# A change to a kernel

A Trainium2 kernel in raw Bass. Each change is traced through the code before it is run; then its result is given, and at the end why.

## The inputs

From the reference program:

~~~python
kernel_name = 'mk_xattn_ffn_d4_seqx_r8_ff7ce0'
~~~

The reference program's inputs, by name, type and shape:

~~~text
x: float32 [32, 64, 128]
ctx_1024: float32 [32, 64, 128]
fside_Bx16xSxS2_0: float32 [32, 16, 64, 64]
fside_SxS2_0: float32 [64, 64]
mask_BxSxS2_bf1: bool [32, 64, 64]
mask_BxS2_bf0: bool [32, 64]
L0_xattn_Wq: float32 [128, 128]
L0_xattn_bq: float32 [128]
L0_xattn_Wk: float32 [128, 128]
L0_xattn_bk: float32 [128]
L0_xattn_Wv: float32 [128, 128]
L0_xattn_bv: float32 [128]
L0_xattn_Wo: float32 [128, 128]
L0_xattn_bo: float32 [128]
L0_ffn_Wr: float32 [128, 8]
L0_ffn_br: float32 [8]
L0_ffn_W1: float32 [8, 128, 512]
L0_ffn_W2: float32 [8, 512, 128]
L1_xattn_W: float32 [128, 256]
L1_xattn_b: float32 [128]
L1_ffn_fast_b: float32 [16, 16]
L1_ffn_w_fc: float32 [512, 128]
L1_ffn_w_proj: float32 [128, 512]
L1_ffn_u: float32 [512, 16]
L1_ffn_v: float32 [16, 128]
L1_ffn_gate: float32 []
L2_xattn_Wq: float32 [128, 128]
L2_xattn_Wkv: float32 [128, 256]
L2_xattn_Wo: float32 [128, 128]
L2_xattn_rel_bias: float32 [32, 16]
L2_ffn_U1: float32 [128, 32]
L2_ffn_V1: float32 [32, 512]
L2_ffn_b1: float32 [512]
L2_ffn_U2: float32 [512, 32]
L2_ffn_V2: float32 [32, 128]
L2_ffn_b2: float32 [128]
L3_xattn_Wq: float32 [128, 128]
L3_xattn_bq: float32 [128]
L3_xattn_Wk: float32 [128, 128]
L3_xattn_bk: float32 [128]
L3_xattn_Wv: float32 [128, 128]
L3_xattn_bv: float32 [128]
L3_xattn_Wo: float32 [128, 128]
L3_xattn_bo: float32 [128]
L3_ffn_gate_w: float32 [8, 128]
L3_ffn_wg: float32 [8, 128, 176]
L3_ffn_wu: float32 [8, 128, 176]
L3_ffn_wd: float32 [8, 176, 128]
L3_ffn_swg: float32 [128, 352]
L3_ffn_swu: float32 [128, 352]
L3_ffn_swd: float32 [352, 128]
~~~

## The kernel

This version passes the check below. Parts that the changes do not touch are left out, as marked.

~~~python
from contextlib import ExitStack
import numpy as np
import concourse.bass as bass
from concourse import mybir
ALU = mybir.AluOpType
ACT = mybir.ActivationFunctionType
AX_X = mybir.AxisListType.X
F32 = mybir.dt.float32
F16 = mybir.dt.float16
U8 = mybir.dt.uint8
U32 = mybir.dt.uint32
ds = bass.ds
P = 128
B, S, D = 32, 64, 128
H, DH = 16, 8
TILES = B * S // P
CH = 2 * P
GR = 4 * P
GROUPS = TILES // 4
FF = 512
FT = FF // P
E = 8
MI = 176
MC = 88
EPS = 1e-5
QK_SCALE = float(DH) ** -0.5
NEG = -1e9
SATURATED = 16.635532
BUCKETS = 32
REL = 2 * S - 1
# ... lines 31 to 36 stand in the diff
PHASES = [0, "moe0", "lin1", "ffn1", 2, "ffn2", 3, "moe3"]
def bass_transformer(nc, A, K, out):
    ctx = ExitStack()
    with ctx:
        def sb(name, shape, dt=F32):
            return ctx.enter_context(nc.sbuf_tensor(name, shape, dt))
        def sem(name):
            return ctx.enter_context(nc.semaphore(name))
# ... lines 45 to 50 left out
        place_tab = sb("place_tab", [P, 2 * TILES + 1], U32)
        before = sb("before", [P, P])
        ones = sb("ones", [P, P])
        rel_onehot = sb("rel_onehot", [BUCKETS, REL + 1])
        minus_half = sb("minus_half", [P, 4])
        x = sb("x", [P, TILES * D])
        ctxT = sb("ctxT", [P, B * S])
        tok_in = sb("tok_in", [P, TILES * D])
# ... lines 59 to 72 left out
        br0 = sb("br0", [P, E])
# ... lines 74 to 112 left out
        mask_words = sb("mask_words", [P, TILES, S // 4], U32)
        pad_words = sb("pad_words", [P, TILES, S // 4], U32)
        cap0 = sb("cap0", [P, TILES * S])
        add3 = sb("add3", [P, TILES * S])
# ... lines 117 to 132 left out
        pay = sb("pay", [P, TILES, 2, ROW])
        pay_row = pay[:, :, :, :].rearrange("p t c r -> p (t c r)")
# ... lines 135 to 139 left out
        cat = [sb(f"cat{n}", [P, 2, P]) for n in range(2)]
        catT = sb("catT", [P, P])
        xnF = sb("xnF", [P, 4, D])
        lnF = sb("lnF", [P, GR])
        stF = sb("stF", [P, 4, 6])
        mvF = sb("mvF", [P, 4, 2])
# ... lines 146 to 163 stand in the diff
        nblk = sb("nblk", [P, E])
        cumb = sb("cumb", [P, E])
        cmp8 = sb("cmp8", [P, 40, E])
        blkf = sb("blkf", [P, 2, 40])
        blk = sb("blk", [P, 2, 40], U32)
        xin = [work[:, n * (ROW + D):n * (ROW + D) + ROW] for n in range(NX)]
# ... lines 170 to 176 left out
        psO = ctx.enter_context(nc.psum_tensor("psO", [P, 512], F32))
        psL = ctx.enter_context(nc.psum_tensor("psL", [P, 512], F32))
        psQ = ctx.enter_context(nc.psum_tensor("psQ", [P, 512], F32))
        psC = ctx.enter_context(nc.psum_tensor("psC", [P, 512], F32))
        rel_dram = nc.dram_tensor("rel_scratch", (H, S, P), F32).ap()
        batch_dram = nc.dram_tensor("batch_scratch", (B, D), F32).ap()
        dispatched = nc.dram_tensor("dispatched", (E * REGION + P, ROW), F32).ap()
        results = nc.dram_tensor("results", (2 * TOK, D), F32).ap()
        r_rt = sem("r_rt")
        r_e = sem("r_e")
        r_cnt = sem("r_cnt")
        r_oh = sem("r_oh")
        r_dup = sem("r_dup")
        r_top = sem("r_top")
        r_slot = sem("r_slot")
        r_sent = sem("r_sent")
        r_tab = sem("r_tab")
        r_tail = sem("r_tail")
        pad_ready = sem("pad_ready")
# ... lines 196 to 219 left out
        dve_prep = sem("dve_prep")
# ... lines 221 to 255 left out
        f_stat = sem("f_stat")
        f_rstd = sem("f_rstd")
        f_xn = sem("f_xn")
        f_lnp = sem("f_lnp")
        f_ln = sem("f_ln")
        f_xb = sem("f_xb")
        f_bn = sem("f_bn")
        f_x = sem("f_x")
# ... lines 264 to 274 left out
        KIND = {"moe0": "moe", "lin1": "lin", "ffn1": "plain", "ffn2": "plain", "moe3": "moe"}
        FFN = {k: n for n, k in enumerate(p for p in PHASES if p in KIND)}
        F_BEFORE = {p: sum(q in KIND for q in PHASES[:n]) for n, p in enumerate(PHASES) if p in ATT}
        F_AFTER_A = {p: ATT[PHASES[n - 1]] + 1 for n, p in enumerate(PHASES) if p in KIND and PHASES[n - 1] in ATT}
        MOE = {"moe0": 0, "moe3": 1}
        CHOICES = {"moe0": 1, "moe3": 2}
        NBLOCKS = {k: -(-((CHOICES[k] * TOK + E * (P - 1)) // P) // NX) * NX for k in MOE}
        NBLOCKS["shared"] = TILES
        BLOCK0 = {"moe0": 0, "shared": NBLOCKS["moe0"], "moe3": NBLOCKS["moe0"] + TILES}
        SCATTERED = {"moe0": 0, "moe3": NBLOCKS["moe0"] // NX}
        SENT = {"moe0": 16 * TILES, "moe3": 16 * 3 * TILES}
        psH = [psO, psL]
        def tab(name):
            at, n = RT[name]
            return route_tab[:, at:at + n]
        set_ps = [psQ, psC]
        bv_twice = xnF[:, 0:2, :]
        def tr(pe, dst, src, k):
            return nc.tensor.transpose(dst, src, ident[0:k, 0:k])
        w1T_ps = w1T[:, :, :]
        def setup_jobs():
            mm = nc.tensor.matmul
            add, mul = ALU.add, ALU.mult
# ... lines 298 to 305 left out
            def pe(ps):
                for h2 in range(2):
                    r = mm(ps[:, 0:D], bv_twice[0:64, h2, :], wo0[0:64, h2, :], start=(h2 == 0), stop=(h2 == 1))
                return r
            jobs.append(([(ld_a0, 16 * 9), (bv_ready, 1)], pe,
                         lambda ps: nc.vector.tensor_tensor(bias_out[:, 0, :], ps[:, 0:D], bias_out[:, 0, :], add)))
# ... lines 312 to 317 left out
            def pe(ps):
                return mm(ps[:, 0:D], bv_col[:, 0:1].broadcast_to([P, P]), w3T[:, 3, :], start=True, stop=True)
            jobs.append(([], pe,
                         lambda ps: nc.vector.tensor_tensor(bias_out[:, 1, :], ps[:, 0:D], bias_out[:, 1, :], add)))
# ... lines 322 to 343 left out
            jobs.append(([], lambda ps: mm(ps[0:16, 0:D], fastT[:, :], v_raw[:, :], start=True, stop=True),
# ... lines 345 to 391 left out
        def _(sp):
            for t, k in ((ident, "ident"), (head_mask, "head_mask"), (dup_mask, "dup_mask"), (route_tab, "route_tab"),
                         (place_tab, "place_tab"), (before, "before")):
                sp.dma_start(t[:], K[k]).then_inc(ld_const, 16)
            sp.dma_start(rel_onehot[:, 0:REL], K["rel_onehot"]).then_inc(ld_const, 16)
            sp.dma_start(tok_in[:].rearrange("p (t d) -> p t d", t=TILES),
                         A["ctx_1024"].rearrange("(t b) s d -> (b s) t d", b=2)).then_inc(ld_ctx, 16)
            sp.dma_start(x[:].rearrange("p (t d) -> p t d", t=TILES),
# ... lines 400 to 410 left out
            sp.dma_start(rel_dram[:, :, 0:REL], rel_row[:, 0:REL].unsqueeze(1).broadcast_to([H, S, REL])).then_inc(rel_out, 16)
# ... lines 412 to 418 left out
            for b in range(2):
                sp.dma_start(tok_in[b * S:(b + 1) * S].rearrange("p (t d) -> p t d", t=TILES),
                             batch_dram.rearrange("(t b) d -> b t d", b=2)[b].partition_broadcast(S)).then_inc(batch_in, 16)
            def chunk_load(n, c, cg):
                sp.wait_ge(a_vp, cg - 1)
                for d in range(2):
                    sp.dma_start(ctxc[n][:, :, d, :], ctxT[:, ds(c * CH, CH)].rearrange("p (b s) -> p b s", b=4)).then_inc(a_ctx[n], 16)
            def side_load(n, i):
                sp.wait_ge(a_ev, 2 * (32 + i - 4 + 1))
                for b in range(2):
                    sp.dma_start(side[n][b * S:(b + 1) * S],
                                 A["fside_Bx16xSxS2_0"][ds(2 * i + b, 1)].rearrange("a h q k -> q (a h) k"))\
                      .then_inc(a_side[n], 16)
            def moe(kind):
                m = MOE[kind]
                if kind == "moe3":
                    def load_tile(n, t, k):
                        if isinstance(t, int):
                            if t % 4 == 0:
                                sp.wait_ge(f_xn, GROUPS * FFN[kind] + t // 4 + 1)
                        wait_apart(sp, b_xt, k - (NX - 1))
                        sp.dma_start(xin[n][:, 0:D], pay_row[:, ds(t * 2 * ROW, D)]).then_inc(b_ld[n], 16)
                    b0 = BLOCK0["shared"]
                    for t in range(NX):
                        if t == 0:
                            sp.wait_ge(f_xn, GROUPS * FFN[kind] + GROUPS)
                        load_tile(t, t, b0 + t)
                    with sp.Fori(1, TILES // NX) as j:
                        for n in range(NX):
# ... lines 448 to 453 stand in the diff
                sc0 = SCATTERED[kind]
                def load_block(n, b, first):
                    row_at = sp.value_load(blk[0:1, 0, ds(b, 1)], min_val=0, max_val=E * REGION)
                    if not (first and b0 == 0):
                        wait_apart(sp, b_xt, b + (b0 - NX + 1))
                    if not first:
                        sp.wait_ge(b_sc[n], (b - n) * (16 // NX) + 16 * sc0)
                    sp.dma_start(xin[n], dispatched[ds(row_at, P), :]).then_inc(b_ld[n], 16)
# ... lines 462 to 468 left out
                for g in range(GROUPS):
                    for c in range(CHOICES[kind]):
                        sp.dma_start(pay_row[:, c * TOK + g * GR:c * TOK + (g + 1) * GR].rearrange("p (t d) -> p t d", t=4),
                                     results[c * TOK + g * GR:c * TOK + (g + 1) * GR].rearrange("(t p) d -> p t d", p=P))\
                          .then_inc(b_res[g], 16)
            sp.wait_ge(pad_ready, 1)
            sp.dma_start(dispatched[E * REGION:E * REGION + P, :], pad_row[:, :]).then_inc(pad_out, 16)
# ... lines 476 to 504 left out
            if "moe3" in FFN:
                moe("moe3")
            sp.wait_ge(f_x, GROUPS * len(FFN))
            sp.wait_ge(a_x, 3 * TILES)
            sp.dma_start(out.rearrange("(t b) s d -> (b s) t d", b=2),
                         x[:].rearrange("p (t d) -> p t d", t=TILES)).then_inc(stored, 16)
            sp.wait_ge(stored, 16)
        mm = nc.tensor.matmul
        @block.tensor
        def _(pe):
# ... lines 515 to 586 left out
            def cat_transpose(m, i):
# ... lines 588 to 590 left out
                tr(pe, psC[:, 0:P], cat[m][:, 0, :], P).then_inc(a_ctp, 1)
# ... lines 592 to 641 left out
            def ffn_ln(G):
                pe.wait_ge(f_xn, G + 1)
                if not (isinstance(G, int) and G == 0):
                    pe.wait_ge(f_ln, G)
# ... lines 646 to 648 left out
            def plain(kind):
                f0 = GROUPS * FFN[kind]
                win, wout = (w1eff, w1out) if kind == "ffn1" else (w2in, w2out)
                up, read, hid, y = fs[kind]
                def group(g, last):
                    pe.wait_ge(f_ln, g + (f0 + 1))
                    for f in range(FT):
                        if f >= 2 or not isinstance(g, int) or g > 0:
                            pe.wait_ge(read, g * FT + (f - 1))
                        mm(psS[:, f % 2, :], win[:, f * P:(f + 1) * P], lnF[:, :], start=True, stop=True).then_inc(up, 1)
# ... lines 659 to 661 left out
                    if not (isinstance(g, int) and g == 0):
                        pe.wait_ge(f_x, g + f0)
# ... lines 664 to 673 left out
            def linear():
                f0 = GROUPS * FFN["lin1"]
                y = fs["lin1"][3]
                def group(g, last):
                    pe.wait_ge(f_ln, g + (f0 + 1))
                    if not (isinstance(g, int) and g == 0):
                        pe.wait_ge(f_x, g + f0)
# ... lines 681 to 690 left out
            def blocks(kind):
# ... lines 692 to 701 left out
                def x_transpose(q, b):
# ... lines 703 to 705 left out
                    tr(pe, psQ[:, 0:P], xin[q][:, 0:D], P).then_inc(b_xt, 1)
                def up(q, b):
# ... lines 708 to 710 left out
                    if kind == "shared":
                        mm(psT[:, q % 2, 0:4 * MC], xbT[q % 2], s_gu[:, 1, :], start=True, stop=True)
                        r = mm(psS[:, q % 2, 0:4 * MC], xbT[q % 2], s_gu[:, 0, :], start=True, stop=True)
                    else:
                        w = FF if kind == "moe0" else 2 * MI
                        r = mm(psS[:, q % 2, 0:w], xbT[q % 2], expert_w[:, ds(expert(b) * w, w)], start=True, stop=True)
# ... lines 717 to 724 left out
                def down(q, b):
# ... lines 726 to 729 left out
                    for f in range(chunks):
                        if kind == "shared":
                            w = s_down[:, f, :]
                        elif kind == "moe0":
                            w = expert_w[:, ds(e * (FT * D) + (E * FF + f * D), D)]
                        else:
                            w = expert_w[0:MC, ds(e * (2 * D) + (E * 2 * MI + f * D), D)]
                        r = mm(psC[:, 0:D], hbT[q % 2][0:kk, f * P:(f + 1) * P], w, start=(f == 0), stop=(f == chunks - 1))
# ... lines 738 to 747 left out
                if kind != "shared":
                    pe.wait_ge(r_tab, m + 1)
                staggered(pe, nb, step)
            def moe(kind):
                f0, m = GROUPS * FFN[kind], MOE[kind]
                w = router0 if kind == "moe0" else gate3T
                for g in range(GROUPS):
                    G, R = f0 + g, GROUPS * m + g
                    pe.wait_ge(f_xn, G + 1)
                    if G:
                        pe.wait_ge(f_ln, G)
                    for t in range(4):
# ... lines 760 to 772 stand in the diff
                else:
                    pe.wait_ge(ld_moe0, 16 * 9)
                blocks(kind)
                pe.wait_ge(b_ye, BLOCK0[kind] + NBLOCKS[kind])
            for ph in PHASES:
                if ph in ATT:
                    if ph:
                        pe.wait_ge(f_x, GROUPS * F_BEFORE[ph])
# ... lines 781 to 787 left out
        def _(ac):
            loads = [(wqk0[:, 0, :], A["L0_xattn_Wq"]), (wqk0[:, 1, :], A["L0_xattn_Wk"]), (wqk0[:, 2, :], A["L0_xattn_Wv"]),
# ... lines 790 to 793 left out
                     (router0[:], A["L0_ffn_Wr"]), (br0[:], A["L0_ffn_br"].partition_broadcast(P))]
            assert len(loads) == 9
            for o, i in loads:
                ac.dma_start(o, i).then_inc(ld_a0, 16)
# ... lines 798 to 812 left out
            with nc.allow_non_contiguous_dma(reason="small bias vectors, a feature to a partition"):
                for n, layer in enumerate((0, 3)):
                    for t, k in ((bq, "bq"), (bk, "bk")):
                        for b in range(2):
                            ac.dma_start(t[b * 64:(b + 1) * 64, n, :],
                                         A[f"L{layer}_xattn_{k}"].rearrange("(h p) -> p h", h=2)).then_inc(ld_mask, 16)
                ac.dma_start(b1[:], A["L2_ffn_b1"].rearrange("(t p) -> p t", p=P)).then_inc(ld_mask, 16)
                for o, i in loads:
                    ac.dma_start(o, i).then_inc(ld_prep, 16)
            assert len(loads) == 24
            ac.wait_ge(ld_mask, 16 * 15)
            def ln_copy(cg):
                ac.wait_ge(a_lnp, cg + 1)
                if not (isinstance(cg, int) and cg == 0):
                    ac.wait_ge(a_qkp, cg)
                act(lnA[:, :], psL[:, 0:CH], ACT.Copy).then_inc(a_ln, 1)
            def qk_copy(a, n, cg, pair0):
                ac.wait_ge(a_qkp, cg + 1)
                if not (isinstance(cg, int) and cg < 2):
                    ac.wait_ge(a_sc, 2 * pair0 - 4)
                if not (isinstance(cg, int) and cg == 0):
                    ac.wait_ge(a_km, 2 * cg)
# ... lines 835 to 837 left out
                for half in range(2):
# ... lines 839 to 842 left out
                    last = act(kT[:, half], k[:, half], ACT.Identity,
                               bias=0.0 if L is None else bk[:, L, half:half + 1])
                last.then_inc(a_q, 1)
            def v_high(n, cg, pair0):
                ac.wait_ge(a_v, cg + 1)
                if not (isinstance(cg, int) and cg < 2):
                    ac.wait_ge(a_pv, pair0 - 2)
                act(v_hi[n][:, :, :, :, 0:8].rearrange("p u b h d -> p (u b h) d"),
                    v_f32[:, :, :].rearrange("p c (h d) -> p (c h) d", d=8), ACT.Copy).then_inc(a_vhi, 1)
            def exponent(m, i):
                ac.wait_ge(a_sub, i + 1)
                act(sc[m], sc[m], ACT.Exp).then_inc(a_exp, 1)
            def p_high(i):
                for half in range(2):
                    ac.wait_ge(a_tr, 2 * i + half + 1)
                    if half == 0 and not (isinstance(i, int) and i == 0):
                        ac.wait_ge(a_pv, i)
                    act(p_hi[:, 4 * half:4 * half + 4, :].rearrange("p j t -> p (j t)"), psT[:, half, :],
                        ACT.Copy).then_inc(a_hi, 1)
            def cat_copy(i, ia):
                ac.wait_ge(a_ctp, ia + 1)
                act(catT[:, :], psC[:, 0:P], ACT.Copy).then_inc(a_ct, 1)
# ... lines 865 to 897 left out
            def ffn_ln(G, wait_read):
                ac.wait_ge(f_lnp, G + 1)
                wait_read()
                act(lnF[:, :], psL[:, :], ACT.Copy).then_inc(f_ln, 1)
            def ff_start(kind):
                f0 = GROUPS * FFN[kind]
                ffn_ln(f0, lambda: ac.wait_ge(f_x, f0) if f0 else None)
            def plain(kind):
                f0 = GROUPS * FFN[kind]
                up, read, hid, y = fs[kind]
                def group(g, last):
                    for f in range(FT):
                        ac.wait_ge(up, g * FT + (f + 1))
                        if f == 0 and not (isinstance(g, int) and g == 0):
                            ac.wait_ge(y, g)
# ... lines 913 to 916 left out
                    if not last:
                        ffn_ln(g + (f0 + 1), lambda: None)
                ff_start(kind)
                group(0, False)
                with ac.Fori(1, GROUPS - 1) as g:
                    group(g, False)
                group(GROUPS - 1, True)
            def linear():
                f0 = GROUPS * FFN["lin1"]
                y = fs["lin1"][3]
                ff_start("lin1")
                with ac.Fori(0, GROUPS - 1) as g:
                    ffn_ln(g + (f0 + 1), lambda: ac.wait_ge(y, g + 1))
            def blocks(kind):
                b0, nb = BLOCK0[kind], NBLOCKS[kind]
                def since(k, sm, v):
                    if not (isinstance(k, int) and k < 0):
                        ac.wait_ge(sm, v)
                def x_copy(q, b):
                    k = b + b0
                    ac.wait_ge(b_xt, k + 1)
                    since(k - 2, b_m1, k - 1)
                    act(xbT[q % 2], psQ[:, 0:P], ACT.Copy).then_inc(b_xc, 1)
                def activate(q, b):
                    k = b + b0
                    ac.wait_ge(b_m1, k + 1)
# ... lines 943 to 949 left out
                def h_copy(q, b):
                    k = b + b0
                    ac.wait_ge(b_t2, k + 1)
                    since(k - 2, b_m2, k - 1)
                    n = (4 if kind == "shared" else 2) * P
                    act(hbT[q % 2][0:MC, 0:n], psH[q % 2][0:MC, 0:n], ACT.Copy).then_inc(b_hc, 1)
# ... lines 956 to 959 left out
                        activate((q + 1) % NX, s + 1)
                    if lo >= 0 and kind != "moe0" and (hi is None or s < nb):
                        h_copy(q, s)
                staggered(ac, nb, step)
            def moe(kind):
# ... lines 965 to 973 stand in the diff
                            ac.wait_ge(f_x, f0)
# ... lines 975 to 985 stand in the diff
            for ph in PHASES:
                if ph in ATT:
                    attention(ATT[ph])
                else:
                    {"plain": plain, "lin": lambda k: linear(), "moe": moe}[KIND[ph]](ph)
        @block.gpsimd
        def _(pool):
# ... lines 993 to 995 left out
            def ln_rstd(stat, done, mv, rs, k, nt):
                wait_apart(pool, stat, k + 1)
                nc.gpsimd.tensor_scalar(rs[:, 0:nt, 0], mv[:, 0:nt, 1], EPS, 1.0, ALU.add, ALU.mult).then_inc(done, 1)
                pool.wait_ge(done, 2 * k + 1)
                nc.gpsimd.tensor_tensor(rs[:, 0:nt, 1], rs[:, 0:nt, 0], minus_half[:, 0:nt], ALU.pow).then_inc(done, 1)
            def subtract(m, i):
                pool.wait_ge(a_mx, i + 1)
                nc.gpsimd.tensor_tensor(sc[m], sc[m],
                                        mx[m][:, :].unsqueeze(2).broadcast_to([P, H, S]), ALU.subtract).then_inc(a_sub, 1)
            def key_heads(n, cg, pair0, part):
                if part == 0:
# ... lines 1007 to 1009 left out
                for r in range(4 * part, 4 * part + 4):
                    last = nc.gpsimd.tensor_scalar(k_heads[n][:, :, :, r, :].rearrange("p h u s -> p (h u) s"),
                                                   kT[:, :, :, :].rearrange("p h u s -> p (h u) s"),
                                                   head_mask[:, r:r + 1], 1.0, ALU.mult, ALU.mult)
                last.then_inc(a_km, 1)
            def add_bias(c, cg, a):
                pool.wait_ge(a_xn, cg + 1)
                xs = x[:, ds(c * CH, CH)].rearrange("p (t d) -> p t d", t=2)
                nc.gpsimd.tensor_tensor(xs, xs, bias_out[:, a // 2, :].unsqueeze(1).broadcast_to([P, 2, D]), ALU.add).then_inc(a_xb, 1)
            def attention(a):
                def ln(cg):
                    ln_rstd(a_stat, a_rstd, mvA, rsA, cg, 2)
                def step(u, j, more=True):
# ... lines 1023 to 1026 left out
                    subtract(u, i)
# ... lines 1028 to 1047 left out
            def ffn_ln(g, G, bias):
                ln_rstd(f_stat, f_rstd, mvF, rsF, G, 4)
                if bias is not None:
                    pool.wait_ge(f_xn, G + 1)
                    xs = x[:, ds(g * GR, GR)]
                    if bias == "lin1":
                        nc.gpsimd.tensor_tensor(xs, xs, tok_in[:, ds(g * GR, GR)], ALU.add).then_inc(f_xb, 1)
                    else:
                        xs = xs.rearrange("p (t d) -> p t d", t=4)
                        nc.gpsimd.tensor_tensor(xs, xs, bias_out[:, 2, :].unsqueeze(1).broadcast_to([P, 4, D]), ALU.add).then_inc(f_xb, 1)
            def plain(kind):
                f0 = GROUPS * FFN[kind]
                if kind == "lin1":
                    pool.wait_ge(batch_in, 32)
                with pool.Fori(0, GROUPS) as g:
                    ffn_ln(g, g + f0, None if kind == "ffn1" else kind)
            def scatter(dst, places, src, s, limit):
                nc.gpsimd.indirect_dma_start(dst, bass.IndirectOffsetOnAxis(ap=places, axis=0), src, None,
                                             bounds_check=limit, oob_is_err=False).then_inc(s, 16)
# ... lines 1067 to 1090 stand in the diff
                if ph in ATT:
                    attention(ATT[ph])
                else:
                    {"plain": plain, "lin": plain, "moe": moe}[KIND[ph]](ph)
        tt, ts_, stt = nc.vector.tensor_tensor, nc.vector.tensor_scalar, nc.vector.scalar_tensor_tensor
        @block.vector
        def _(v):
            nc.vector.memset(ones[:], 1.0)
            nc.vector.memset(pad_row[:], 0.0)
# ... lines 1100 to 1106 left out
            for n in range(2):
                nc.vector.tensor_copy(v_hi[n][:, :, :, :, 8].rearrange("p u b h -> p (u b) h"),
                                      dup_mask[:, 0:P:8].unsqueeze(1).broadcast_to([P, 4, H])).then_inc(zeroed_v, 1)
            nc.vector.tensor_copy(pad_row[:, D + 1:D + 2].bitcast(U32), place_tab[:, 2 * TILES:2 * TILES + 1]).then_inc(pad_ready, 1)
            for c in range(2):
                nc.vector.tensor_copy(pay[:, :, c, D + 1].bitcast(U32), place_tab[:, c * TILES:(c + 1) * TILES])
            v.wait_ge(ld_mask, 16 * 15)
            v.wait_ge(ld_x, 16)
            def own(ins):
                chain[0] += 1
                ins.then_inc(dve_prep, 1)
                v.wait_ge(dve_prep, chain[0])
            chain = [0]
            m8 = mask_words[:, :, :].rearrange("p t k -> p (t k)").bitcast(U8)
            ts_(cap0[:, :], m8, 3.0e38, NEG, ALU.mult, ALU.add).then_inc(cap_ready, 1)
            v.wait_ge(ld_a0, 16 * 9)
            nc.vector.tensor_copy(bv_twice.rearrange("p h (b s) -> p h b s", b=2),
                                  bv_row[:, :].rearrange("p (s h) -> p h s", h=2).unsqueeze(2).broadcast_to([P, 2, 2, 64]))\
# ... lines 1125 to 1133 left out
            own(ts_(add3[:, :], p8, -3.0e38, 1.0e38, ALU.mult, ALU.mult))
            a3 = add3[:, :].rearrange("p (t k) -> p t k", t=TILES)
            own(tt(a3, a3, amask[:, :].unsqueeze(1).broadcast_to([P, TILES, S]), ALU.add))
            v.wait_ge(ld_prep, 16 * 24)
            def bitlinear(w, s, n, width):
                w3 = w.rearrange("p (n d) -> p n d", n=n)
                own(nc.vector.tensor_reduce(s[:, 0:n], w3, axis=AX_X, op=ALU.add, apply_absolute_value=True))
                own(ts_(s[:, 0:n], s[:, 0:n], 1.0 / width, 1e-5, ALU.mult, ALU.max))
                own(ts_(s[:, 4:4 + n], s[:, 0:n], 0.5, None, ALU.mult))
                half = s[:, 4:4 + n].unsqueeze(2).broadcast_to([P, n, width])
                t3 = tern[:, :, :].rearrange("p a b -> p (a b)").rearrange("p (n d) -> p n d", n=n)
                c3 = hT[:, 0, :].rearrange("p (n d) -> p n d", n=n)
                own(tt(t3, w3, half, ALU.is_gt))
                own(stt(c3, w3, -1.0, half, ALU.mult, ALU.is_gt))
                own(tt(t3, t3, c3, ALU.subtract))
                own(tt(t3, t3, w3, ALU.subtract))
# ... lines 1150 to 1159 left out
            def stats(xs, nt, st, mv, stat, k, busy):
                for t in range(nt):
                    last = nc.vector.bn_stats(st[:, t, :], xs(t))
                last.then_inc(stat[0], 1)
                busy()
                wait_apart(v, stat[0], k + 1)
                for t in range(nt):
                    last = nc.vector.bn_aggr(mv[:, t, :], st[:, t, :])
                last.then_inc(stat[1], 1)
            def normalise(xs, nt, xn, mv, rs, rstd, k, done):
                v.wait_ge(rstd, 2 * k + 2)
                for t in range(nt):
                    last = ts_(xn[:, t, :], xs(t), mv[:, t, 0:1], rs[:, t, 1:2], ALU.subtract, ALU.mult)
                last.then_inc(done, 1)
# ... lines 1174 to 1180 left out
            def evacuate(a, m, i, ii):
                if not (isinstance(i, int) and i < 4):
                    v.wait_ge(a_tr, 2 * i - 6)
                if a == 2:
                    v.wait_ge(a_side[m], 32 * (i - 32 - m) // 4 + 32 if isinstance(i, int) else (i - (32 + m)) * 8 + 32)
                    stt(side[m], side[m], 2.0,
                        add3[:, ds(ii * S, S)].unsqueeze(1).broadcast_to([P, H, S]), ALU.mult, ALU.add).then_inc(a_sidef, 1)
# ... lines 1188 to 1203 left out
            def values(n, cg):
# ... lines 1205 to 1207 left out
                tt(v_f32[:, :, :], psQ[:, :].rearrange("p (c d) -> p c d", c=4),
                   dup_mask[:, :].unsqueeze(1).broadcast_to([P, 4, D]), ALU.mult).then_inc(a_v, 1)
            def v_low(n, cg, pair0):
# ... lines 1211 to 1213 left out
                tt(v_lo[n][:, :, :, :, 0:8].rearrange("p u b h d -> p (u b h) d"),
                   v_f32[:, :, :].rearrange("p c (h d) -> p (c h) d", d=8),
                   v_hi[n][:, :, :, :, 0:8].rearrange("p u b h d -> p (u b h) d"), ALU.subtract).then_inc(a_vlo, 1)
            def p_low(i):
                for half in range(2):
# ... lines 1219 to 1222 left out
                    tt(p_lo[:, r, :].rearrange("p j t -> p (j t)"), psT[:, half, :],
                       p_hi[:, r, :].rearrange("p j t -> p (j t)"), ALU.subtract).then_inc(a_lo, 1)
            def concat(a, m, i, ia):
# ... lines 1226 to 1229 left out
                for b in range(2):
                    r = slice(b * 64, b * 64 + 64)
                    last = nc.vector.reciprocal(rsum[r, :], o[r, b, :, 8])
                last.then_inc(a_rs, 1)
                v.wait_ge(a_rs, i + 1)
                for b in range(2):
# ... lines 1236 to 1244 left out
                    last = tt(dst, src, rr, ALU.mult)
                last.then_inc(a_cat, 1)
            def residual(a, i, ii, cg):
# ... lines 1248 to 1250 left out
                xs = x[:, ds(ii * D, D)]
                tt(xs, xs, psC[:, P:2 * P], ALU.add).then_inc(a_x, 1)
            def attention(a):
# ... lines 1254 to 1275 left out
                def wait_x(c):
                    if a:
                        f = GROUPS * (F_BEFORE[(0, 2, 3)[a]] - 1)
                        v.wait_ge(f_x, c // 2 + f + 1 if isinstance(c, int) else FXJ[0] + (f + 2))
# ... lines 1280 to 1283 left out
                for c in range(2):
                    if a:
                        v.wait_ge(f_x, GROUPS * (F_BEFORE[(0, 2, 3)[a]] - 1) + 1)
# ... lines 1287 to 1299 left out
            def x_tile(g):
                return lambda t: x[:, ds(g * GR + t * D, D)]
            def f_stats(g, G, prev):
                prev(g)
                stats(x_tile(g), 4, stF, mvF, (f_bn, f_stat), G,
                      lambda: None if isinstance(G, int) and G == 0 else v.wait_ge(f_xn, G))
            def f_normalise(g, G):
                if not (isinstance(G, int) and G == 0):
                    v.wait_ge(f_lnp, G)
                normalise(x_tile(g), 4, xnF, mvF, rsF, f_rstd, G, f_xn)
            def before_phase(kind):
# ... lines 1311 to 1314 left out
                return lambda g: v.wait_ge(f_x, g + (k + 1))
            def plain(kind):
                f0 = GROUPS * FFN[kind]
                _, read, hid, y = fs[kind]
                prev = before_phase(kind)
                def group(g, last):
                    if not last:
                        f_stats(g + 1, g + (f0 + 1), prev)
                    for f in range(FT):
                        if kind == "ffn1":
                            v.wait_ge(read, g * FT + (f + 1))
                            tt(hT[:, f, :], hT[:, f, :], hT[:, f, :], ALU.mult).then_inc(hid, 1)
                        if f == 1 and not last:
                            f_normalise(g + 1, g + (f0 + 1))
                    v.wait_ge(y, g + 1)
                    if kind != "ffn1":
                        v.wait_ge(f_xb, g + (GROUPS * (kind == "ffn2") + 1))
                    xs = x[:, ds(g * GR, GR)]
                    tt(xs, xs, psT[:, 0, :], ALU.add).then_inc(f_x, 1)
                f_stats(0, f0, prev)
                f_normalise(0, f0)
# ... lines 1336 to 1365 stand in the diff
                else:
                    nc.vector.tensor_copy(counted[:, :, :], chosen[:, 0]).then_inc(r_oh, 1)
# ... lines 1368 to 1398 stand in the diff
                own(tt(cmp8[:, 0:E, :], nblk[:, :].unsqueeze(1).broadcast_to([P, E, E]),
                       tab("le").rearrange("p (e f) -> p e f", e=E), ALU.mult))
                own(nc.vector.reduce_sum(cumb[:, :], cmp8[:, 0:E, :], axis=AX_X))
                own(tt(cmp8[:, 0:nb, :], cumb[:, :].unsqueeze(1).broadcast_to([P, nb, E]),
                       tab("k")[:, 0:nb].unsqueeze(2).broadcast_to([P, nb, E]), ALU.is_le))
                own(nc.vector.reduce_sum(blkf[:, 1, 0:nb], cmp8[:, 0:nb, :], axis=AX_X))
                own(tt(cmp8[:, 0:nb, :], cmp8[:, 0:nb, :], nblk[:, :].unsqueeze(1).broadcast_to([P, nb, E]), ALU.mult))
                own(nc.vector.reduce_sum(blkf[:, 0, 0:nb], cmp8[:, 0:nb, :], axis=AX_X))
                own(tt(blkf[:, 0, 0:nb], tab("k")[:, 0:nb], blkf[:, 0, 0:nb], ALU.subtract))
                own(ts_(blkf[:, 0, 0:nb], blkf[:, 0, 0:nb], float(P), None, ALU.mult))
# ... lines 1409 to 1416 stand in the diff
                def since(k, sm, val):
                    if not (isinstance(k, int) and k < 0):
                        v.wait_ge(sm, val)
                def h_copy(q, b):
                    k = b + b0
                    v.wait_ge(b_t2, k + 1)
                    since(k - 2, b_m2, k - 1)
                    nc.vector.tensor_copy(hbT[q % 2], psH[q % 2][:, :]).then_inc(b_hc, 1)
                def gate(q, b):
# ... lines 1426 to 1430 left out
                    tt(hb[q % 2][:, 0:n], gated[q % 2][:, 0:n], up, ALU.mult).then_inc(b_hd, 1)
                def result(q, b):
                    k = b + b0
                    v.wait_ge(b_m2, k + 1)
                    if kind == "shared":
                        xs = x[:, ds(b * D, D)]
                        tt(xs, xs, psC[:, 0:D], ALU.add).then_inc(b_ye, 1)
                    else:
                        ts_(yb[q], psC[:, 0:D], xin[q][:, D:D + 1], None, ALU.mult).then_inc(b_ye, 1)
                def step(q, s, lo=-2, hi=None):
                    if kind == "moe0" and lo >= 0 and (hi is None or s < nb):
                        h_copy(q, s)
                    if kind != "moe0" and lo >= -1 and (hi is None or s + 1 < nb):
                        gate((q + 1) % NX, s + 1)
                    if lo >= 1:
                        result((q - 1) % NX, s - 1)
                staggered(v, nb, step)
# ... lines 1448 to 1473 stand in the diff
                blocks(kind)
                for g in range(GROUPS):
                    n = CHOICES[kind]
                    v.wait_ge(b_res[g], 16 * (1 if kind == "moe0" else 1 + n))
                    xs = x[:, g * GR:(g + 1) * GR]
                    if n == 2:
                        own(tt(xs, xs, pay_row[:, TOK + g * GR:TOK + (g + 1) * GR], ALU.add))
                    tt(xs, xs, pay_row[:, g * GR:(g + 1) * GR], ALU.add).then_inc(f_x, 1)
# ... lines 1482 to 1494 left out
def constants():
    part = np.arange(P)
# ... lines 1497 to 1502 left out
    return {
        "ident": np.eye(P, dtype=f),
        "head_mask": (part[:, None] % 64 // DH == np.arange(8)[None, :]).astype(f),
        "dup_mask": (part[:, None] // 64 == part[None, :] // DH % 2).astype(f),
        "route_tab": np.concatenate([
            np.broadcast_to(t.astype(f).ravel(), (P, t.size)) for t in (
                np.arange(E), np.arange(E) * REGION, np.arange(TILES) * P,
                np.arange(E)[None, :] <= np.arange(E)[:, None], np.arange(40))] + [part[:, None].astype(f)], axis=1),
        "place_tab": np.concatenate([part[:, None] + P * np.arange(2 * TILES)[None, :],
                                     np.full((P, 1), NOWHERE)], axis=1).astype(np.uint32),
        "before": (part[:, None] < part[None, :]).astype(f),
# ... lines 1514 to 1535 left out
~~~

## The check

Each version is built for the chip and then run in the instruction-level simulator with its race detector on. The run must end, and the outputs must be finite and agree with the reference within bounds. A version can fail by a data race, a semaphore race, a deadlock, NaN or inf, wrong values, a read of memory that it has not written, or a refusal by the build. The simulator fills memory that was never written with NaN and refuses most reads of bytes that still belong to an earlier tile. The race detector takes semaphore waits and drains, with what follows from them, as order. Queue order serves between TensorE's matmuls and transposes, except in the row-tile case below; on another engine it does not order a compute instruction's write after an earlier compute instruction's read, whatever the distance. It also counts as data races, when nothing orders them, two engines on one PSUM bank and 32-partition quadrant, reads included; two matmuls from different row tiles of one tiling mode into one bank and quadrant; and two Pool instructions in which different Q7 cores both read or both write the same 16 partitions, the cores being counted from each operand's start partition. A wait on an engine's compute instruction covers its earlier compute instructions. Most reads of SBUF or PSUM bytes last written under another tensor's name are refused, padding included.

## Change 1, to the kernel above

~~~diff
--- before.py
+++ after.py
@@ -31,6 +31,7 @@
 TOK = B * S
 REGION = TOK + P
 ROW = D + 2
+RT_T = 8
 NX = 8
 NOWHERE = 1 << 20
 RT = {"iota": (0, E), "base": (8, E), "k128": (16, TILES), "le": (32, E * E), "k": (96, 40), "part": (136, 1)}
@@ -146,18 +147,21 @@
         rsF = sb("rsF", [P, 4, 2])
         hT = sb("hT", [P, FT, GR])
         pad_row = sb("pad_row", [P, ROW])
-        logit = sb("logit", [P, 4, E])
-        top8 = sb("top8", [P, 4, E])
-        idx8 = sb("idx8", [P, 4, E], U32)
-        idxf = sb("idxf", [P, 2, 4])
-        chosen = sb("chosen", [P, 2, 4, E])
-        counted = sb("counted", [P, 4, E])
-        prob = sb("prob", [P, 4, E])
-        psum8 = sb("psum8", [P, 4])
-        pw = sb("pw", [P, 4, 2])
-        run = sb("run", [P, 5, E])
-        spot = sb("spot", [P, 2, 4, E])
-        slotf = sb("slotf", [P, 2, 4])
+        stM = sb("stM", [P, TILES, 6])
+        mvM = sb("mvM", [P, TILES, 2])
+        rsM = sb("rsM", [P, TILES, 2])
+        logit = sb("logit", [P, RT_T, E])
+        top8 = sb("top8", [P, RT_T, E])
+        idx8 = sb("idx8", [P, RT_T, E], U32)
+        idxf = sb("idxf", [P, 2, RT_T])
+        chosen = sb("chosen", [P, 2, RT_T, E])
+        counted = sb("counted", [P, RT_T, E])
+        prob = sb("prob", [P, RT_T, E])
+        psum8 = sb("psum8", [P, RT_T])
+        pw = sb("pw", [P, RT_T, 2])
+        run = sb("run", [P, E])
+        spot = sb("spot", [P, 2, RT_T, E])
+        slotf = sb("slotf", [P, 2, RT_T])
         slot = sb("slot", [P, 2, TILES], U32)
         tail = sb("tail", [P, E], U32)
         cnt = sb("cnt", [P, E])
@@ -448,6 +452,9 @@
                             load_tile(n, NX * j + n, NX * j + (b0 + n))
                 b0, nb = BLOCK0[kind], NBLOCKS[kind]
                 sp.wait_ge(r_tab, m + 1)
+                for e in range(E):
+                    end = sp.value_load(tail[0:1, e:e + 1], min_val=0, max_val=(E - 1) * REGION + TOK)
+                    sp.dma_start(dispatched[ds(end, P), :], pad_row[:, :]).then_inc(r_tail, 16)
                 sp.wait_ge(r_sent, SENT[kind])
                 sp.wait_ge(r_tail, 16 * E * (m + 1))
                 sp.wait_ge(pad_out, 16)
@@ -760,13 +767,18 @@
                         r = tr(pe, psL[:, t * P:(t + 1) * P], pay[:, 4 * g + t, 0, 0:D], P)
                     r.then_inc(f_lnp, 1)
                     pe.wait_ge(f_ln, G + 1)
-                    for t in range(4):
-                        r = mm(psO[:, t * E:(t + 1) * E], lnF[:, t * P:(t + 1) * P], w[:, :], start=True, stop=True)
+                    for t in range(4 * g, 4 * g + 4):
+                        r = mm(psO[:, t * E:(t + 1) * E], lnF[:, (t % 4) * P:(t % 4 + 1) * P], w[:, :], start=True, stop=True)
                     r.then_inc(r_rt, 1)
-                    pe.wait_ge(r_oh, R + 1)
-                    mm(psQ[:, 0:4 * E], before[:, :], counted[:, :, :], start=True, stop=True)
-                    mm(psQ[:, 4 * E:8 * E], ones[:, :], counted[:, :, :], start=True, stop=True).then_inc(r_cnt, 1)
-                pe.wait_ge(r_slot, GROUPS * (m + 1))
+                for h in range(TILES // RT_T):
+                    pe.wait_ge(r_oh, TILES // RT_T * m + h + 1)
+                    mm(psQ[:, 0:RT_T * E], before[:, :], counted[:, :, :], start=True, stop=False)
+                    for t in range(1, RT_T):
+                        mm(psQ[:, t * E:RT_T * E], ones[:, :], counted[:, 0:RT_T - t, :], start=False, stop=(t == RT_T - 1))
+                    for t in range(RT_T):
+                        r = mm(psQ[:, RT_T * E:(RT_T + 1) * E], ones[:, :], counted[:, t, :], start=(t == 0), stop=(t == RT_T - 1))
+                    r.then_inc(r_cnt, 1)
+                pe.wait_ge(r_slot, TILES // RT_T * (m + 1))
                 if kind == "moe3":
                     pe.wait_ge(ld_moe3, 16 * 6)
                     blocks("shared")
@@ -965,9 +977,6 @@
                 f0, m = GROUPS * FFN[kind], MOE[kind]
                 for g in range(GROUPS):
                     G, R = f0 + g, GROUPS * m + g
-                    if kind == "moe3":
-                        ac.wait_ge(f_xn, G + 1)
-                        act(pay[:, 4 * g:4 * g + 4, 1, 0:D], pay[:, 4 * g:4 * g + 4, 0, 0:D], ACT.Copy).then_inc(r_dup, 1)
                     ac.wait_ge(f_lnp, G + 1)
                     if g == 0:
                         if f0:
@@ -975,11 +984,16 @@
                     else:
                         ac.wait_ge(r_rt, R)
                     act(lnF[:, :], psL[:, :], ACT.Copy).then_inc(f_ln, 1)
+                for h in range(TILES // RT_T):
+                    R = TILES // RT_T * m + h
                     ac.wait_ge(r_top, R + 1)
                     if kind == "moe0":
                         act(psum8[:, :], top8[:, :, 0], ACT.Exp, scale=-1.0).then_inc(r_e, 1)
                     else:
                         act(prob[:, :, :], prob[:, :, :], ACT.Exp).then_inc(r_e, 1)
+                        ac.wait_ge(f_xn, f0 + GROUPS // 2 * (h + 1))
+                        ts = slice(RT_T * h, RT_T * (h + 1))
+                        act(pay[:, ts, 1, 0:D], pay[:, ts, 0, 0:D], ACT.Copy).then_inc(r_dup, 1)
                 if kind == "moe3":
                     blocks("shared")
                 blocks(kind)
@@ -1067,24 +1081,20 @@
             def moe(kind):
                 f0, m = GROUPS * FFN[kind], MOE[kind]
                 for g in range(GROUPS):
-                    ln_rstd(f_stat, f_rstd, mvF, rsF, f0 + g, 4)
-                    if g:
-                        send(kind, m, g - 1)
-                send(kind, m, GROUPS - 1)
-                pool.wait_ge(r_tab, m + 1)
-                pool.wait_ge(pad_ready, 1)
-                for e in range(E):
-                    scatter(dispatched, tail[:, e:e + 1], pad_row[:, :], r_tail, E * REGION - 1)
+                    ts = slice(4 * g, 4 * g + 4)
+                    ln_rstd(f_stat, f_rstd, mvM[:, ts], rsM[:, ts], f0 + g, 4)
+                for h in range(TILES // RT_T):
+                    send(kind, m, h)
                 b0, nb = BLOCK0[kind], NBLOCKS[kind]
                 with pool.Fori(0, nb // NX) as j:
                     for n in range(NX):
                         wait_apart(pool, b_ye, NX * j + (b0 + n + 1))
                         scatter(results, xin[n][:, D + 1:D + 2].bitcast(U32), yb[n], b_sc[n], 2 * TOK - 1)
-            def send(kind, m, g):
-                pool.wait_ge(r_slot, GROUPS * m + g + 1)
+            def send(kind, m, h):
+                pool.wait_ge(r_slot, TILES // RT_T * m + h + 1)
                 if kind == "moe3":
-                    pool.wait_ge(r_dup, g + 1)
-                for t in range(4 * g, 4 * g + 4):
+                    pool.wait_ge(r_dup, h + 1)
+                for t in range(RT_T * h, RT_T * (h + 1)):
                     for c in range(CHOICES[kind]):
                         scatter(dispatched, slot[:, c, t:t + 1], pay[:, t, c, :], r_sent, E * REGION - 1)
             for ph in PHASES:
@@ -1336,30 +1346,31 @@
                 with v.Fori(0, GROUPS - 1) as g:
                     group(g, False)
                 group(GROUPS - 1, True)
-            def route(kind, g, R):
+            def route(kind, h, R):
                 n = CHOICES[kind]
-                v.wait_ge(r_rt, R + 1)
-                lg = psO[:, 0:4 * E].rearrange("p (t e) -> p t e", t=4)
+                ts = slice(RT_T * h, RT_T * (h + 1))
+                v.wait_ge(r_rt, GROUPS * MOE[kind] + GROUPS // 2 * (h + 1))
+                lg = psO[:, RT_T * E * h:RT_T * E * (h + 1)].rearrange("p (t e) -> p t e", t=RT_T)
                 if kind == "moe0":
-                    own(tt(logit[:, :, :], lg, br0[:, :].unsqueeze(1).broadcast_to([P, 4, E]), ALU.add))
+                    own(tt(logit[:, :, :], lg, br0[:, :].unsqueeze(1).broadcast_to([P, RT_T, E]), ALU.add))
                     own(ts_(logit[:, :, :], logit[:, :, :], SATURATED, None, ALU.min))
                 else:
                     own(nc.vector.tensor_copy(logit[:, :, :], lg))
-                for t in range(4):
+                for t in range(RT_T):
                     last = nc.vector.max(top8[:, t, :], logit[:, t, :])
                 if kind == "moe0":
                     last.then_inc(r_top, 1)
                     v.wait_ge(r_top, R + 1)
                 else:
                     own(last)
-                    tt(prob[:, :, :], top8[:, :, :], top8[:, :, 0:1].broadcast_to([P, 4, E]), ALU.subtract).then_inc(r_top, 1)
-                for t in range(4):
+                    tt(prob[:, :, :], top8[:, :, :], top8[:, :, 0:1].broadcast_to([P, RT_T, E]), ALU.subtract).then_inc(r_top, 1)
+                for t in range(RT_T):
                     last = nc.vector.max_index(idx8[:, t, :], top8[:, t, :], logit[:, t, :])
                 own(last)
                 own(nc.vector.tensor_copy(idxf[:, 0:n, :].rearrange("p c t -> p t c"), idx8[:, :, 0:n]))
                 for c in range(n):
-                    last = tt(chosen[:, c, :, :], tab("iota").unsqueeze(1).broadcast_to([P, 4, E]),
-                              idxf[:, c, :].unsqueeze(2).broadcast_to([P, 4, E]), ALU.is_equal)
+                    last = tt(chosen[:, c, :, :], tab("iota").unsqueeze(1).broadcast_to([P, RT_T, E]),
+                              idxf[:, c, :].unsqueeze(2).broadcast_to([P, RT_T, E]), ALU.is_equal)
                 own(last)
                 if n == 2:
                     tt(counted[:, :, :], chosen[:, 0], chosen[:, 1], ALU.add).then_inc(r_oh, 1)
@@ -1368,31 +1379,30 @@
                 v.wait_ge(r_e, R + 1)
                 if kind == "moe0":
                     own(ts_(psum8[:, :], psum8[:, :], 1.0, None, ALU.add))
-                    own(nc.vector.reciprocal(pay[:, 4 * g:4 * g + 4, 0, D], psum8[:, :]))
+                    own(nc.vector.reciprocal(pay[:, ts, 0, D], psum8[:, :]))
                 else:
                     own(nc.vector.reduce_sum(psum8[:, :], prob[:, :, :], axis=AX_X))
                     own(nc.vector.reciprocal(psum8[:, :], psum8[:, :]))
-                    own(tt(pw[:, :, :], prob[:, :, 0:2], psum8[:, :].unsqueeze(2).broadcast_to([P, 4, 2]), ALU.mult))
+                    own(tt(pw[:, :, :], prob[:, :, 0:2], psum8[:, :].unsqueeze(2).broadcast_to([P, RT_T, 2]), ALU.mult))
                     own(nc.vector.reduce_sum(psum8[:, :], pw[:, :, :], axis=AX_X))
                     own(ts_(psum8[:, :], psum8[:, :], 1e-20, None, ALU.add))
                     own(nc.vector.reciprocal(psum8[:, :], psum8[:, :]))
-                    own(tt(pay[:, 4 * g:4 * g + 4, :, D], pw[:, :, :], psum8[:, :].unsqueeze(2).broadcast_to([P, 4, 2]), ALU.mult))
-                if g == 0:
-                    own(nc.vector.tensor_copy(run[:, 0, :], tab("base")))
-                else:
-                    own(nc.vector.tensor_copy(run[:, 0, :], run[:, 4, :]))
+                    own(tt(pay[:, ts, :, D], pw[:, :, :], psum8[:, :].unsqueeze(2).broadcast_to([P, RT_T, 2]), ALU.mult))
+                if h == 0:
+                    own(nc.vector.tensor_copy(run[:, :], tab("base")))
                 v.wait_ge(r_cnt, R + 1)
-                for t in range(4):
-                    own(tt(run[:, t + 1, :], run[:, t, :], psQ[:, (4 + t) * E:(5 + t) * E], ALU.add))
-                own(tt(counted[:, :, :], psQ[:, 0:4 * E].rearrange("p (t e) -> p t e", t=4), run[:, 0:4, :], ALU.add))
+                own(tt(counted[:, :, :], psQ[:, 0:RT_T * E].rearrange("p (t e) -> p t e", t=RT_T),
+                       run[:, :].unsqueeze(1).broadcast_to([P, RT_T, E]), ALU.add))
+                own(tt(run[:, :], run[:, :], psQ[:, RT_T * E:(RT_T + 1) * E], ALU.add))
                 for c in range(n):
                     last = tt(spot[:, c], chosen[:, c], counted[:, :, :], ALU.mult)
                 own(last)
                 own(nc.vector.reduce_sum(slotf[:, 0:n, :], spot[:, 0:n], axis=AX_X))
-                nc.vector.tensor_copy(slot[:, 0:n, 4 * g:4 * g + 4], slotf[:, 0:n, :]).then_inc(r_slot, 1)
+                nc.vector.tensor_copy(slot[:, 0:n, ts], slotf[:, 0:n, :]).then_inc(r_slot, 1)
             def block_table(kind, m):
                 nb = NBLOCKS[kind]
-                own(tt(cnt[:, :], run[:, 4, :], tab("base"), ALU.subtract))
+                nc.vector.tensor_copy(tail[:, :], run[:, :])
+                own(tt(cnt[:, :], run[:, :], tab("base"), ALU.subtract))
                 own(tt(cmp8[:, 0:TILES, :], cnt[:, :].unsqueeze(1).broadcast_to([P, TILES, E]),
                        tab("k128").unsqueeze(2).broadcast_to([P, TILES, E]), ALU.is_gt))
                 own(nc.vector.reduce_sum(nblk[:, :], cmp8[:, 0:TILES, :].rearrange("p k e -> p e k"), axis=AX_X))
@@ -1409,8 +1419,6 @@
                 own(stt(blkf[:, 0, 0:nb], blkf[:, 1, 0:nb], float(REGION), blkf[:, 0, 0:nb], ALU.mult, ALU.add))
                 own(ts_(blkf[:, 0, 0:nb], blkf[:, 0, 0:nb], float(E * REGION), None, ALU.min))
                 own(ts_(blkf[:, 1, 0:nb], blkf[:, 1, 0:nb], float(E - 1), None, ALU.min))
-                own(ts_(run[:, 4, :], run[:, 4, :], tab("part"), None, ALU.add))
-                nc.vector.tensor_copy(tail[:, :], run[:, 4, :])
                 nc.vector.tensor_copy(blk[:, :, 0:nb], blkf[:, :, 0:nb]).then_inc(r_tab, 1)
             def blocks(kind):
                 b0, nb = BLOCK0[kind], NBLOCKS[kind]
@@ -1448,26 +1456,28 @@
             def moe(kind):
                 f0, m = GROUPS * FFN[kind], MOE[kind]
                 prev = before_phase(kind)
+                def statistics(g):
+                    ts = slice(4 * g, 4 * g + 4)
+                    prev(g)
+                    stats(x_tile(g), 4, stM[:, ts], mvM[:, ts], (f_bn, f_stat), f0 + g, lambda: None)
                 def normal(g):
-                    G = f0 + g
-                    f_stats(g, G, prev)
-                    v.wait_ge(f_rstd, 2 * G + 2)
-                    if m and g == 0:
-                        v.wait_ge(f_x, GROUPS)
+                    v.wait_ge(f_rstd, 2 * (f0 + g) + 2)
                     xs = x_tile(g)
-                    for t in range(4):
-                        last = ts_(pay[:, 4 * g + t, 0, 0:D], xs(t), mvF[:, t, 0:1], rsF[:, t, 1:2], ALU.subtract, ALU.mult)
+                    for t in range(4 * g, 4 * g + 4):
+                        last = ts_(pay[:, t, 0, 0:D], xs(t - 4 * g), mvM[:, t, 0:1], rsM[:, t, 1:2], ALU.subtract, ALU.mult)
                     last.then_inc(f_xn, 1)
                 if m:
                     v.wait_ge(f_x, GROUPS)
                     for c in range(2):
                         last = nc.vector.tensor_copy(pay[:, :, c, D + 1].bitcast(U32), place_tab[:, c * TILES:(c + 1) * TILES])
                     own(last)
-                normal(0)
+                statistics(0)
                 for g in range(GROUPS):
                     if g + 1 < GROUPS:
-                        normal(g + 1)
-                    route(kind, g, GROUPS * m + g)
+                        statistics(g + 1)
+                    normal(g)
+                for h in range(TILES // RT_T):
+                    route(kind, h, TILES // RT_T * m + h)
                 block_table(kind, m)
                 if kind == "moe3":
                     blocks("shared")
~~~

### Trace

1. Hunks in order.
- Constants: RT_T = 8 is added. The tile sizes given are P = 128, B*S = 2048, TILES = 16, GROUPS = 4, so there are TILES // RT_T = 2 halves.
- Tensors: stM, mvM and rsM are new. logit, top8, idx8, idxf, chosen, counted, prob, psum8, pw, spot and slotf go from 4 to 8 tiles. run shrinks to [P, E].
- SP moe: eight pad-tail DMAs at rows read from tail, incrementing r_tail.
- PE moe: logits go to psO columns by absolute tile. The r_oh wait and the psQ count matmuls leave the group loop for a loop over two halves. The r_slot target changes.
- ACT moe: the lnF copies form one loop. Exp and the duplicate copy move to a loop over halves.
- Pool moe: ln_rstd uses mvM and rsM; send runs per half; the tail scatters are gone.
- DVE: route runs per half, run is a single row, tail is copied early, and the statistics, normal and route order is changed.

2. Space. Bytes per partition: stM 384, mvM 128, rsM 128. The doubled tensors add 128 each for logit, top8, idx8, counted and prob, 256 each for chosen and spot, 32 each for idxf, slotf and pw, and 16 for psum8. run gives back 128. That is about 1.8 KiB. The total cannot be formed from the printed lines, and the growth is small.

3. New statistics tensors: who writes them before the first read? `stats(x_tile(g), 4, stM[:, ts], mvM[:, ts], (f_bn, f_stat), ...)` writes stM, then `wait_apart(v, stat[0], k + 1)` precedes bn_aggr, which writes mvM and increments f_stat. Pool's ln_rstd waits on f_stat and writes rsM. normal waits `f_rstd, 2 * (f0 + g) + 2`. For g = 0 in moe0 that is 2, for g = 3 it is 8, matching two increments per group. Each group has its own columns, so the dropped f_xn and f_lnp waits leave no reuse inside a phase. This closes.

4. SP tail pads. `nc.vector.tensor_copy(tail[:, :], run[:, :])` stands before the r_tab increment on DVE, and SP waits `r_tab, m + 1`; a wait on an engine's compute instruction covers its earlier compute instructions, so the value_load is ordered. The run it copies was finished by own(). The largest end is (E-1)*REGION + TOK, and 128 rows from there reach E*REGION, inside dispatched. A count of at most TOK leaves the pad within its own region, clear of the scattered rows. r_tail grows by 16 * 8 per phase, which matches `16 * E * (m + 1)`. SP has already waited on pad_ready. No fault here.

5. Count matmuls. `mm(psQ[:, 0:RT_T * E], before, counted, start=True, stop=False)` covers 64 columns. For t = 1 the ones matmul takes counted tiles 0..6 into columns 8..63; for t = 7, tile 0 into 56..63. So tile j receives all the earlier tiles' counts. Bits are set by the first matmul, so the later ones add. The next group opens columns 64..71 with start=True, which clears the bank's bits but not its data, as the Trainium skill's PSUM page states; the first group is by then complete. The sum is right, and route adds run then advances run by columns 64..71.

6. psQ and counted reuse at h = 1. PE waits `r_oh` 2, incremented by route(1) after route(0)'s psQ reads on DVE; that wait covers them. DVE's overwrite of counted in route(0) follows `v.wait_ge(r_cnt, R + 1)`, after the last count matmul. Ordered.

7. ACT at halves. r_top 1 is met in route(0), ACT writes psum8 or prob and increments r_e; DVE waits r_e before reading. At h = 1, r_top 2 comes after route(0)'s reads. For moe3 the duplicate waits f_xn f0 + 2 and f0 + 4, and r_dup 1 and 2 match Pool's `h + 1`. Closed.

8. psO: can PE write it while DVE reads it? Before the change PE did `pe.wait_ge(r_oh, R + 1)` inside the group loop. route increments r_oh after its read of psO, so the next group's logit matmuls came after that read. The diff moves that wait below the loop over all four groups.

Trip by trip in moe0 on PE: g = 0 writes psO columns 0..31 and r_rt becomes 1; g = 1 writes 32..63, r_rt 2; g = 2 writes 64..95, r_rt 3; g = 3 writes 96..127, r_rt 4. The waits PE meets before the g = 3 logits are f_xn 4, f_ln 3 and f_ln 4.

On DVE, route(0) waits `GROUPS * MOE[kind] + GROUPS // 2 * (h + 1)` = 2 on r_rt, then reads `psO[:, 0:64]`. That orders it after groups 0 and 1 only.

9. Does some chain close it the other way? For PE's g = 3 logits to follow the read, something DVE increments after the read must be awaited. f_xn 4 comes from normal(3), which DVE issues before route(0). f_ln 4 comes from ACT after f_lnp 4 and r_rt 3; neither depends on route. The first DVE increments after the read are those of own() on dve_prep, then r_top and r_oh, and PE's first printed wait among these stands after the group loop. For the read to follow the matmuls, DVE would need r_rt 4, but it awaits 2. normal(3) needs only f_rstd 8, from Pool, which does not wait on PE. So the pair is unordered both ways, and group 2's matmuls too have no printed order with that read.

10. Are disjoint columns enough? psO is [P, 512] F32, one 2 KiB bank. The logits cover all 128 partitions and so does the DVE read. The PSUM page says that TensorE writes and VectorE reads of one bank and quadrant collide even at disjoint columns, and the check counts this as a race. route(1) waits r_rt 4 and is safe; moe3 repeats the fault with r_rt 6 against 7 and 8.

11. Remaining places. Deadlock: the PE group loop needs only f_xn, f_ln and f_lnp, none waiting on route, so it drains; r_slot 2 is reached after two halves. Values appear intact by step 5.

12. Forecast: the unordered pair is route(0)'s read of psO on DVE against PE's logit matmuls for groups 2 and 3 in the same bank. The detector works from waits, so this should be reported in moe0 whatever the timing. No earlier build refusal or hang was found. The expected failure is a data race through a PSUM bank conflict.

Verdict before the run: it fails with a data race (chance of passing: 5 in 100).

### Result

The version failed with a data race.

~~~text
PsumBankConflict: PSUM bank conflict (core 0): PE WRITE(psO) and the earlier DVE READ(psO) both use PSUM bank 4, partitions 0-31, and nothing orders them: the earlier instruction is DVE instruction #332 and engine PE is only synchronized with DVE instructions through #327.
Prior Instruction I-9548 : DVE TensorTensor wait:S[r_rt]>=2 out=[dt.float32@logit_set:[[64, 128], [1, 64]]] in=[dt.float32@psO_set:[[512, 128], [1, 64]], dt.float32@br0_set:[[8, 128], [0, 8], [1, 8]]] op=AluOpType.add  update:S[dve_prep]++1
Current Instruction I-2172 :  PE Matmult wait:S[f_ln]>=3 out=[dt.float32@psO_set+64:[[512, 128], [1, 8]]] in=[dt.float32@router0_set:[[8, 128], [1, 8]], dt.float32@lnF_set:[[512, 128], [1, 128]]] start_tensor_calc=True stop_tensor_calc=True tile_size=(128, 128) tile_position=(0, 0) 
~~~

## Trying a fix

Steps 8 to 10 found it: the prior DVE TensorTensor waits r_rt>=2 and reads psO columns 0-63; the PE Matmult writes from column 64, group 2's logits, in bank 4. A repair must put both halves' reads after all four groups; moe3 shares the wait.

~~~diff
--- before.py
+++ after.py
@@ -1350,5 +1350,5 @@
                 n = CHOICES[kind]
                 ts = slice(RT_T * h, RT_T * (h + 1))
-                v.wait_ge(r_rt, GROUPS * MOE[kind] + GROUPS // 2 * (h + 1))
+                v.wait_ge(r_rt, GROUPS * (MOE[kind] + 1))
                 lg = psO[:, RT_T * E * h:RT_T * E * (h + 1)].rearrange("p (t e) -> p t e", t=RT_T)
                 if kind == "moe0":
~~~

Both halves now read psO after r_rt 4 in moe0 and 8 in moe3, and PE's next printed psO writes come after the r_slot wait. The PE group loop waits on nothing from route, so no deadlock arises, and no space is added. What remains is a second fault hidden so far: the count group in psQ, whose columns are closed by narrower matmuls, or the tail DMAs on SP. Chance of passing: 84 in 100.

The patched version passed the check.

The run confirms that ordering route(0)'s read after groups 2 and 3 removes the reported race, and it shows no second fault; the patched version was not run on a chip. The patch cures the fault. It gives up the overlap of route(0) with those groups. "A repair must put both halves' reads after all four groups" is too strong: a separate bank for groups 2 and 3 would also serve, as would a PE wait on route(0)'s r_oh before group 2's logits.

## Why change 1 failed

The rule comes from the check and the PSUM page: a TensorE write and a VectorE read of one bank and 32-partition quadrant must be ordered, even at disjoint columns. Before change 1, `pe.wait_ge(r_oh, R + 1)` stood inside PE's group loop, so each group's logits followed DVE's read of the group before.

On a chip, the harm comes whenever the two overlap in time: by that page the collision raises PSUM_COLLISION, status 1004, and colliding reads mostly return wrong data.

The trace in hindsight. The forecast before the first run was right. Step 8 decided it with `r_rt` 2 against writes by groups 2 and 3; step 9 ruled out order in either direction and step 10 supplied the bank rule.

Step 2 is false in its sum, "about 1.8 KiB": 640 + 640 + 512 + 112 − 128 is 1776 bytes, 1.73 KiB. Step 3 is false in "the dropped f_xn and f_lnp waits": before the change the moe phases' normal() called f_stats, which waits on f_xn, but not f_normalise, where the f_lnp wait stands, so of these two only the f_xn wait was dropped; its conclusion stands. Step 11 is false in "needs only f_xn, f_ln and f_lnp": PE increments f_lnp, which ACT awaits; ACT also awaits r_rt for g above 0. Its conclusion of no hang there stands.

The first result settles the group 2 pair in moe0. The moe3 repeat (r_rt 6) was not reached in the failing version; the patched version waits for r_rt 8 there. That version keeps the tail, count and statistics edits of steps 3 to 7 and passed in the simulator.

To carry over. When a change takes a wait out of a producer loop so that the consumer works in larger batches, check whether the producer's later trips still write the PSUM bank that the consumer is reading; disjoint columns of one bank and quadrant do not separate them.
